# A change to a kernel

A Trainium2 kernel in raw Bass. Each change is traced through the code before it is run; then its result is given, and at the end why.

## The inputs

From the reference program:

~~~python
kernel_name = 'mk_prb_d2_jaxref_r8_92b0a2'
~~~

The reference program's inputs, by name, type and shape:

~~~text
L0_attn_x: float32 [1, 2048, 128]
L0_attn_norm_weight: float32 [128]
L0_attn_Wk: float32 [64, 128]
L0_attn_Wv: float32 [128, 128]
L0_attn_Wq: float32 [64, 128]
L0_attn_eta: float32 [64]
L0_attn_Wout: float32 [128, 128]
L0_ffn_w_gate: float32 [128, 16]
L0_ffn_w_noise: float32 [128, 16]
L0_ffn_W1: float32 [16, 128, 256]
L0_ffn_b1: float32 [16, 256]
L0_ffn_W2: float32 [16, 256, 128]
L0_ffn_b2: float32 [16, 128]
L1_attn_wq: float32 [1, 128, 128]
L1_attn_wk: float32 [1, 128, 128]
L1_attn_wv: float32 [1, 128, 128]
L1_attn_wo: float32 [128, 128]
L1_ffn_w1_w: float32 [512, 128]
L1_ffn_w1_s: float32 [512]
L1_ffn_w2_w: float32 [512, 128]
L1_ffn_w2_s: float32 [512]
L1_ffn_h1_w: float32 [512, 512]
L1_ffn_h1_s: float32 [512]
L1_ffn_h2_w: float32 [512, 512]
L1_ffn_h2_s: float32 [512]
L1_ffn_w3_w: float32 [128, 512]
L1_ffn_w3_s: float32 [128]
~~~

## The kernel

This version passes the check below. Parts that the changes do not touch are left out, as marked.

~~~python
from contextlib import ExitStack
import numpy as np
import concourse.bass as bass
from concourse import mybir
ALU = mybir.AluOpType
ACT = mybir.ActivationFunctionType
AX = mybir.AxisListType
F32 = mybir.dt.float32
I32 = mybir.dt.int32
F16, BF16 = mybir.dt.float16, mybir.dt.bfloat16
P = 128
T, D = 2048, 128
NT = T // P
F = 64
HALF = 16
S = T // HALF
L = 2 * HALF
W = S
LAST = S - 2
SH = S // 2
N = float(F * D)
BANK = 512
EPS_LN, EPS_RMS, ETA_MIN = 1e-5, 1e-6, 1e-6
# ... lines 24 to 31 left out
LIMIT = 2.0 ** 15
C_ID, C_CAUSAL, C_ONES, C_END = 0, 128, 256, 384
PAD = 30
RW = PAD + L + 4
R_G, R_T, R_Q, R_CD, R_D, R_C, R_R, R_B, R_S, R_P, R_E = 0, 1, 2, 5, 6, 9, 10, 13, 14, 15, 16
SCAN = R_E + 1
# ... lines 38 to 47 stand in the diff
def shape_constants():
    c = np.zeros((P, C_END), np.float32)
    i = np.arange(P)
    c[:, C_ID:C_ID + P] = np.eye(P)
    c[:, C_CAUSAL:C_CAUSAL + P] = np.where(i[None, :] > i[:, None], -1e30, 0.0)
    c[:, C_ONES:C_ONES + P] = 1.0
    return c
class Order:
    def __init__(self, engine, semaphore):
        self.engine, self.semaphore, self.n, self.offset = engine, semaphore, 0, 0
    def did(self, instruction):
        instruction.then_inc(self.semaphore, 1)
        self.n += 1
        return self.n
    def need(self, n):
        self.engine.wait_ge(self.semaphore, n + self.offset)
def program(nc, a, out):
    with ExitStack() as ctx:
# ... lines 66 to 72 left out
        con = sb("con", [P, C_END])
        ident = con[:, C_ID:C_ID + P]
        ones = con[:, C_ONES:C_ONES + P]
# ... lines 76 to 85 left out
        st = sb("st", [P, NT, 6])
        mv = sb("mv", [P, NT, 2])
        lnt = sb("lnt", [P, 7, NT])
# ... lines 89 to 127 left out
        lane = take(10 * L).rearrange("p (r t) -> p r t", t=L)
        VB, MM, KD, FD, M2, MR, MZ, WJ, T0, T1 = range(10)
# ... lines 130 to 133 left out
        AL = take(2 * L).rearrange("p (j k) -> p j k", k=2)
        sc = take(7)
        rh, bound, agree = sc[:, 0:2], sc[:, 2:3], sc[:, 3:4]
        gcol, negm, rhb = sc[0:L, 4:5], sc[0:L, 5:6], sc[:, 6:7]
        wts, c0, c1 = take(L), take(HALF), take(L)
        U_LAST, UW, WM = (take(F)[0:L] for _ in range(3))
# ... lines 140 to 165 left out
        ident_b, causal_b = (second(P // 2).bitcast(BF16) for _ in range(2))
        qT1, kT1 = second(T), second(T)
        V1 = second(T).rearrange("p (n e) -> p n e", n=NT)
# ... lines 169 to 196 left out
        PS = ctx.enter_context(nc.psum_tensor("PS", [P, 8, BANK], F32))
# ... lines 198 to 211 left out
        xnt_done, xnt_act, eh_done, eh_act = (sem(n) for n in ("xnt_done", "xnt_act", "eh_done", "eh_act"))
        q_done, qphi_act, q_ready = sem("q_done"), sem("qphi_act"), sem("q_ready")
        last_done, last_act, mrow_ready = (sem(n) for n in ("last_done", "last_act", "mrow_ready"))
# ... lines 215 to 217 left out
        gcol_done, rh_ready, rhb_done, rhb_act, uw_ready, mw_done, mw_act = (
            sem(n) for n in ("gcol_done", "rh_ready", "rhb_done", "rhb_act", "uw_ready", "mw_done", "mw_act"))
        c0_ready, shift_done, agree_ready, count_done, flag_set = (sem(n) for n in ("c0_ready", "shift_done", "agree_ready", "count_done", "flag_set"))
        ao_done, x1_ready = sem("ao_done"), sem("x1_ready")
        token_ready, state_ready, pred_done, d2_ready, ss_done, s_ready = (
            sem(n) for n in ("token_ready", "state_ready", "pred_done", "d2_ready", "ss_done", "s_ready"))
        rows_ready, sum_done, sq_rows_ready, sq_done, var_s_ready, sd_s_ready = (
            sem(n) for n in ("rows_ready", "sum_done", "sq_rows_ready", "sq_done", "var_s_ready", "sd_s_ready"))
        gmt_done, gmt_act, gmw_done, gmw_act = (sem(n) for n in ("gmt_done", "gmt_act", "gmw_done", "gmw_act"))
        tab_in, small_in, h_in = sem("tab_in"), sem("small_in"), [sem(f"h_in{i}") for i in range(2)]
        var2_ready, sd2_ready, shift_ready, xn2_act, xn2_dve, xt2_done, xt2_act = (
            sem(n) for n in ("var2_ready", "sd2_ready", "shift_ready", "xn2_act", "xn2_dve", "xt2_done", "xt2_act"))
        wvo_done, wvo_act, turn_done, skip_done, skip_act, rope_dve, turned_dve, turned_pool = (
            sem(n) for n in ("wvo_done", "wvo_act", "turn_done", "skip_done", "skip_act", "rope_dve", "turned_dve", "turned_pool"))
        v1_done, v1_act = sem("v1_done"), sem("v1_act")
# ... lines 233 to 237 left out
        scales_ready, mask_act = sem("scales_ready"), sem("mask_act")
# ... lines 239 to 244 left out
        def bank(b, rows=P, cols=BANK):
            return PS[0:rows, b, 0:cols]
# ... lines 247 to 274 left out
        def values_in(engine, ch):
            engine.wait_ge(vt_act, min(ch, 1) + 1)
            if ch >= 2:
                engine.wait_ge(vt_dve, ch - 1)
# ... lines 279 to 310 left out
        def general_path(engine, run):
            engine.wait_ge(flag_set, 1)
            agreed = engine.value_load(flag[0:1, 0:1], min_val=0, max_val=1)
            with engine.If(agreed == 0):
                run()
# ... lines 316 to 321 left out
        def _(pe):
            mm, tr = nc.tensor.matmul, nc.tensor.transpose
            def keep_warm(n, b):
                for _ in range(n):
                    mm(PS[:, b, :], warm[:, 0:P], warm[:, :], start=True, stop=True)
            pe.wait_ge(warm_set, 1)
            keep_warm(9, 7)
            pe.wait_ge(x_in[1], 16)
            keep_warm(4, 7)
            pe.wait_ge(var_ready, 1)
            keep_warm(3, 7)
            pe.wait_ge(early_in, 16 * 4)
            def turned_in(h):
                for n in range(8 * h, 8 * h + 8):
                    pe.wait_ge(xr_ready, n + 1)
                    i = tr(PS[:, n // 4, (n % 4) * P:(n % 4 + 1) * P], XR[:, n, :], ident)
                    if n % 4 == 3:
                        i.then_inc(xrt_done, 1)
            def values(ch):
                (pe.wait_ge(xrt_act, ch + 1) if ch < 3 else pe.wait_ge(xrt_dve, 1))
                mm(bank(ch), wvT[:, :], xrT[:, ch * BANK:(ch + 1) * BANK], start=True, stop=True).then_inc(v_done, 1)
            def keys(g):
                for h in range(2):
                    ch = 2 * g + h
                    i = mm(PS[F * h:F * h + F, 4 + g, :], wkT[:, :], xrT[:, ch * BANK:(ch + 1) * BANK], start=True, stop=True)
# ... lines 347 to 392 left out
            for b, (r0, cnt) in enumerate(LANE_RUNS):
                for r in range(r0, r0 + cnt):
                    i = tr(PS[0:W, b, (r - r0) * 3 * L:(r - r0 + 1) * 3 * L], G[0:3 * L, (r - 1) % (HALF + 1), 0:W], ident[0:3 * L, 0:3 * L])
                i.then_inc(lanes_done, 1)
            pe.wait_ge(late_in, 32)
            for b in range(2):
                for hf in range(2):
                    ch = 2 * b + hf
                    i = mm(PS[64 * hf:64 * hf + F, 4 + b, :], wqT[:, :], xrT[:, ch * BANK:(ch + 1) * BANK], start=True, stop=True)
            i.then_inc(q_done, 1)
            pe.wait_ge(xn_ready, NT)
            for n in range(NT):
                if n % 4 == 0:
                    pe.wait_ge(lanes_act, n // 4 + 1)
                i = tr(PS[:, n // 4, (n % 4) * P:(n % 4 + 1) * P], xn[:, n, :], ident)
                if n % 4 == 3:
                    i.then_inc(xnt_done, 1)
            tr(PS[0:L, 7, 0:F], KU[F:P, SH - 2, 1, :], con[F:P, C_ID + F:C_ID + P])
# ... lines 411 to 423 stand in the diff
                b = BEHIND_BANK[k]
                if k == 0:
                    pe.wait_ge(tables_ready, 1)
                if k == 2:
                    pe.wait_ge(sb_ready, 1)
# ... lines 429 to 435 left out
                elif k == 2:
# ... lines 437 to 447 left out
            for j in range(FAR):
                pe.wait_ge(fp_ready, j + 1)
                mm(PS[:, FAR_BANK, j * HALF:(L - 1) * HALF], ident, FPf[j % N_FP][:, 0:(L - 1 - j) * HALF], start=(j == 0), stop=(j == FAR - 1)).then_inc(far_done, 1)
# ... lines 451 to 456 left out
            def expert_output(c):
                whole = PS[:, c, :]
                mm(whole, ident, x[:, 4 * c:4 * c + 4, :].rearrange("p n d -> p (n d)"), start=True, stop=False)
                mm(whole, ident, xn[:, 4 * c:4 * c + 4, :].rearrange("p n d -> p (n d)"), start=False, stop=False)
                mm(whole, con[0:1, C_ONES:C_ONES + P], b2e[0:1, :].unsqueeze(1).broadcast_to([1, 4, D]), start=False, stop=False)
# ... lines 462 to 464 left out
            def memory_output(two, first, end):
                for k in range(first, end):
                    for c in (2 * two, 2 * two + 1):
                        h0 = F * (c % 2)
                        i = mm(PS[:, c, k * P:(k + 1) * P], QT[h0:h0 + F, (4 * two + k) * P:(4 * two + k + 1) * P], MW[h0:h0 + F, :], start=False, stop=(k == 3))
                        if k == 3:
                            i.then_inc(ao_done, 1)
            for j in range(FAR + 1, L):
# ... lines 473 to 495 stand in the diff
                    pe.wait_ge(token_ready, t + 1)
                    mm(PS[:, 4, 0:1], MS, kt, start=True, stop=True)
                    mm(PS[:, 5, 0:D], ones, DIAG, start=True, stop=True).then_inc(pred_done, 1)
                    pe.wait_ge(d2_ready, t + 1)
                    mm(PS[:, 6, 0:1], ones, d2, start=True, stop=True).then_inc(ss_done, 1)
# ... lines 501 to 505 left out
                tr(PS[:, 4, 0:F], MS, con[0:F, C_ID:C_ID + F]).then_inc(gmt_done, 1)
                pe.wait_ge(gmt_act, 1)
                mm(PS[0:F, 7, 0:D], MT, woutT[:, :], start=True, stop=True).then_inc(gmw_done, 1)
                pe.wait_ge(gmw_act, 2)
                for c in range(4):
                    expert_output(c)
                for two in range(2):
# ... lines 513 to 522 stand in the diff
            def normed(c):
                b = 4 * ((c + 1) % 2)
                pe.wait_ge(xn2_act, 2 * c + 2)
                pe.wait_ge(xn2_dve, 2 * c + 2)
                if c >= 2:
                    pe.wait_ge(xt2_act, c - 1)
                for n in range(4 * c, 4 * c + 4):
                    i = tr(PS[:, b, (n % 4) * P:(n % 4 + 1) * P], xn[:, n, :], ident)
                i.then_inc(xt2_done, 1)
            def projected(c):
                b = 4 * ((c + 1) % 2)
                xc = xT[:, c * BANK:(c + 1) * BANK]
                pe.wait_ge(xt2_act, c + 1)
                if c >= 2:
                    pe.wait_ge(rope_dve, 2 * c - 2)
                mm(bank(b + 2), wturn, xc, start=True, stop=True).then_inc(turn_done, 1)
                mm(bank(b + 3), wswap, xc, start=True, stop=True).then_inc(turn_done, 1)
# ... lines 540 to 543 left out
                mm(bank(b + 1), wskip, xc, start=True, stop=True).then_inc(skip_done, 1)
            def values(c):
                b = (4, 0, 5, 1)[c]
                pe.wait_ge(*((xt2_act, c + 3) if c < 2 else (skip_act, 2 * c + 2)))
                for n in range(4 * c, 4 * c + 4):
                    i = mm(PS[:, b, (n % 4) * P:(n % 4 + 1) * P], xT[:, n * P:(n + 1) * P], WVO, start=True, stop=True)
                i.then_inc(v1_done, 1)
# ... lines 551 to 572 left out
            def scores(t):
                if t % 4 == 0:
# ... lines 575 to 577 left out
                    pe.wait_ge(v1_act, max(t // 4 + 1, 2))
                if t == 0:
                    pe.wait_ge(mask_act, 2)
                if t == FULL:
                    pe.wait_ge(hA_ready, PER * FULL)
                for gi, c, cnt in groups_of(t):
# ... lines 584 to 588 left out
                    if last:
                        i = mm(PS[:, k, (cnt - 1) * P:cnt * P], ident_b, causal_b, start=False, stop=True)
                    i.then_inc(s_done, 1)
            def turn_round(t, gi, c, cnt):
# ... lines 593 to 595 left out
                for b in range(c, c + cnt):
                    i = tr(PS[:, 4 + gi % 2, (b - c) * P:(b - c + 1) * P], Pr[t % 2][:, b * P:(b + 1) * P], ident)
                i.then_inc(pt_done, 1)
            def weighted(t, gi, c, cnt):
# ... lines 600 to 602 left out
                for b in range(c, c + cnt):
                    i = mm(PS[:, 7, (t % 4) * D:(t % 4 + 1) * D], PT[t % 2][:, b * P:(b + 1) * P], V1[:, b, :], start=(b == 0), stop=(b == t))
                if c + cnt > t:
                    i.then_inc(pv_done, 1)
            for t in range(NT + 1):
# ... lines 608 to 612 left out
                if t < NT:
                    if t == 0:
                        pe.wait_ge(skip_act, 8)
                        pe.wait_ge(rope_dve, 8)
                        pe.wait_ge(v1_act, 4)
# ... lines 618 to 630 left out
            for layer, (wH, wL, sH, sL, done, read) in enumerate(((h1H, h1L, hAH, hAL, g1_done, g1_act), (h2H, h2L, hBH, hBL, g2_done, g2_act))):
                for ch in range(4):
                    cols = slice(ch * BANK, (ch + 1) * BANK)
                    (pe.wait_ge(low_ready, 4 * ch + 4) if layer else pe.wait_ge(gate_low, NU // 4 * (ch + 1)))
                    for m in range(HT4):
                        u = 4 * ch + m
                        if u >= 8:
                            pe.wait_ge(read, u - 7)
                        elif layer:
                            pe.wait_ge(g1_act, 8 + u + 1)
                        for k in range(HT4):
                            mm(bank(u % 8), wH[:, k, m * P:(m + 1) * P], sH[:, k, cols], start=(k == 0), stop=False)
                            i = mm(bank(u % 8), wL[:, k, m * P:(m + 1) * P], sL[:, k, cols], start=False, stop=(k == HT4 - 1))
                        i.then_inc(done, 1)
            for n in range(NT):
# ... lines 646 to 649 left out
                if n == 12:
                    pe.wait_ge(fits_ready, 1)
                    mm(PS[0:1, 7, 0:1], fits, con[:, C_ONES:C_ONES + 1], start=True, stop=True).then_inc(fits_done, 1)
# ... lines 653 to 658 left out
            def network():
                pe.wait_ge(gw_in, 32)
                pe.wait_ge(out_ready, 4)
                with pe.Fori(0, 4) as c:
                    xc = xT[:, bass.ds(c * BANK, BANK)]
                    for m in range(HT4):
                        mm(bank(m), w1T[:, m * P:(m + 1) * P], xc, start=True, stop=True)
                        mm(bank(4 + m), w2T[:, m * P:(m + 1) * P], xc, start=True, stop=True).then_inc(gz_done, 1)
                    for b0, w, src in ((0, h1G, gA), (4, h2G, gB)):
                        (pe.wait_ge(ga_ready, c * HT4 + HT4) if b0 == 0 else pe.wait_ge(gb_ready, c * 2 * HT4 + HT4))
                        for m in range(HT4):
                            for k in range(HT4):
                                i = mm(bank(b0 + m), w[:, k, m * P:(m + 1) * P], src[:, k, :], start=(k == 0), stop=(k == HT4 - 1))
# ... lines 672 to 680 left out
        def _(act):
            f = nc.scalar.activation
            o = Order(act, act_order)
            act.dma_start(con[:], a["shape_constants"]).then_inc(early_in, 16)
            act.dma_start(wkT[:], a["WkT"]).then_inc(early_in, 16)
            act.dma_start(wvT[:], a["WvT"]).then_inc(early_in, 16)
            def deviations_in(h):
                act.wait_ge(var_ready, h + 1)
                f(lnt[:, 0:2, 8 * h:8 * h + 8], lnt[:, 0:2, 8 * h:8 * h + 8], ACT.Sqrt).then_inc(sd_ready, 1)
            def values_out(ch):
                act.wait_ge(v_done, ch + 1)
                f(VT[:, ch * BANK:(ch + 1) * BANK], bank(ch), ACT.Copy).then_inc(vt_act, 1)
            def values_gram(r):
                b, s0, cnt = V_RUNS[r]
                act.wait_ge(vgram_done, r + 1)
                f(G[2 * L:3 * L, :, s0:s0 + cnt].rearrange("p j s -> p s j"), PS[0:L, b, 0:cnt * (HALF + 1)].rearrange("p (s j) -> p s j", s=cnt),
                  ACT.Copy).then_inc(vgram_act, 1)
            deviations_in(0)
            act.wait_ge(early_in, 16 * 4)
            for b in range(2):
                act.wait_ge(xrt_done, b + 1)
                f(xrT[:, b * BANK:(b + 1) * BANK], bank(b), ACT.Copy, scale=normw[:, 0:1]).then_inc(xrt_act, 1)
# ... lines 703 to 706 left out
            def keys(g):
                act.wait_ge(k_done, g + 1)
                e = KE[:, g * BANK:(g + 1) * BANK]
                o.need(o.did(f(e, bank(4 + g), ACT.Relu, scale=-1.0)))
                f(e, e, ACT.Exp, scale=-1.0).then_inc(kphi_act, 1)
            def scaled_keys(g):
                c0, c1 = K2 * g, K2 * (g + 1)
# ... lines 714 to 716 left out
                f(KU[:, c0:c1, 1, 0:HALF], KU[:, c0:c1, 0, 0:HALF], ACT.Copy, scale=etac[:, 0:1]).then_inc(ku_act, 1)
                f(KU[:, c0:c1 - 1, 1, HALF:L], KU[:, c0 + 1:c1, 0, 0:HALF], ACT.Copy, scale=etac[:, 0:1]).then_inc(ku_act, 1)
            def next_keys(h, g):
                c = K2 * (g + h)
                h0, h1 = slice(F * h, F * h + F), slice(F * (1 - h), F * (1 - h) + F)
                f(KU[h0, K2 * (g + 1) - 1, 0, HALF:L], KU[h1, c, 0, 0:HALF], ACT.Copy).then_inc(ku_act, 1)
                f(KU[h0, K2 * (g + 1) - 1, 1, HALF:L], KU[h1, c, 0, 0:HALF], ACT.Copy, scale=etac[h1, 0:1]).then_inc(ku_act, 1)
            def keys_gram(r):
                act.wait_ge(gram_done, r + 1)
                for h in range(2):
                    i = f(*gram_lanes(r, h), ACT.Copy)
# ... lines 728 to 730 left out
            f(xrT[:, 2 * BANK:3 * BANK], bank(2), ACT.Copy, scale=normw[:, 0:1]).then_inc(xrt_act, 1)
# ... lines 732 to 744 left out
            for b, (r0, cnt) in enumerate(LANE_RUNS):
                act.wait_ge(lanes_done, b + 1)
                f(CC[:, 0:3, r0:r0 + cnt, :], PS[0:W, b, 0:cnt * 3 * L].rearrange("p (j q t) -> p q j t", q=3, t=L), ACT.Copy).then_inc(lanes_act, 1)
            zq = PS[:, 4:6, :].rearrange("p b c -> p (b c)")
            act.wait_ge(q_done, 1)
            f(QT, zq, ACT.Relu).then_inc(qphi_act, 1)
            n = o.did(f(QE, zq, ACT.Relu, scale=-1.0))
            o.need(n)
            f(QE, QE, ACT.Exp, scale=-1.0).then_inc(qphi_act, 1)
            def surprise(j):
                return SG[:, j, 0:R_E].rearrange("p (r k) -> p r k", k=4)[:, :, 1:4]
            act.wait_ge(set_once, SET)
            act.wait_ge(lanes_act, 1)
            f(surprise(0), CC[:, 2, 1, 0:1].unsqueeze(2).broadcast_to([W, 4, 3]), ACT.Sqrt).then_inc(g_ready, 1)
# ... lines 759 to 770 stand in the diff
            act.wait_ge(moe_in, 64)
            for u in range(8 - EH_LATE):
                hidden(u // 4, u % 4)
            def behind(k):
                act.wait_ge(behind_done, k + 1)
                b = BEHIND_BANK[k]
                if k < 2:
                    j0, j1 = ((0, 10), (10, HALF))[k]
                    f(Cr[:, HALF + j0:HALF + j1, 1:4, HALF:L], PS[:, b, 0:(j1 - j0) * 3 * HALF].rearrange("p (j r c) -> p j r c", r=3, c=HALF), ACT.Copy).then_inc(behind_act, 1)
                elif k == 2:
                    n = HALF * HALF
                    f(CC[:, 0, HALF + 1:L + 1, HALF:L], PS[:, b, 0:n].rearrange("p (j t) -> p j t", t=HALF), ACT.Copy).then_inc(behind_act, 1)
                    f(ST[:, R_G, PAD + HALF:PAD + L], PS[:, b, n:n + HALF], ACT.Copy).then_inc(behind_act, 1)
                    f(ST[:, R_CD:R_B + 1:4, PAD + HALF:PAD + L], PS[:, b, n + HALF:n + 4 * HALF].rearrange("p (r t) -> p r t", r=3), ACT.Copy).then_inc(behind_act, 1)
                    f(VS[:, :, HALF:L], PS[:, b, n + 4 * HALF:n + 6 * HALF].rearrange("p (r t) -> p r t", r=2), ACT.Copy).then_inc(behind_act, 1)
                else:
                    n0 = BANK * (k - 3)
                    n1 = min(n0 + BANK, NEAR)
                    f(OJN[1][:, n0:n1], PS[:, b, 0:n1 - n0], ACT.Copy).then_inc(behind_act, 1)
            for j in range(L):
# ... lines 791 to 795 left out
                if j < L - 1:
                    f(ST[:, R_E, PAD + j + 1:PAD + j + 2], of_scan(R_E), ACT.Copy, scale=EPS_LN)
                    act.wait_ge(alpha_ready, j + 1)
                    act.wait_ge(h_ready, j + 1)
                    f(surprise(j + 1), HS[:, j + 1:j + 2].unsqueeze(2).broadcast_to([W, 4, 3]), ACT.Sqrt,
                      scale=of_scan(R_D), bias=AL[:, j, 1:2]).then_inc(g_ready, 1)
                if j < EH_LATE:
                    hidden((8 - EH_LATE + j) // 4, (8 - EH_LATE + j) % 4)
                if j == SB_AT:
                    act.wait_ge(b_ready, 1)
                    f(SB[:, 0:HALF], lane[:, T0, 0:HALF], ACT.Sqrt).then_inc(sb_ready, 1)
                for k in BEHIND_AT.get(j - 1, ()):
                    behind(k)
                if j == FAR:
                    act.wait_ge(far_done, FAR)
                    f(Y[:, FAR:L - 1, HALF:L], PS[:, FAR_BANK, FAR * HALF:(L - 1) * HALF].rearrange("p (l t) -> p l t", t=HALF), ACT.Copy).then_inc(far_act, 1)
            act.wait_ge(wvo_done, 1)
            f(WVO, PS[:, 7, 0:D], ACT.Copy).then_inc(wvo_act, 1)
            act.wait_ge(rhb_done, 1)
            f(rhb, PS[:, 6, HALF:HALF + 1], ACT.Copy).then_inc(rhb_act, 1)
            act.wait_ge(mw_done, 1)
            act.wait_ge(rhb_act, 1)
            for h0 in (0, F):
                f(MW[h0:h0 + F, :], PS[0:F, 7, 0:D], ACT.Copy, scale=rhb[0:F, :]).then_inc(mw_act, 1)
            def general():
                with act.Fori(0, T) as t:
                    act.wait_ge(ss_done, t + 1)
                    f(sp_, PS[:, 6, 0:1], ACT.Sqrt).then_inc(s_ready, 1)
                    act.wait_ge(var_s_ready, t + 1)
                    f(sd, var, ACT.Sqrt).then_inc(sd_s_ready, 1)
                act.wait_ge(gmt_done, 1)
                f(MT, PS[:, 4, 0:F], ACT.Copy).then_inc(gmt_act, 1)
                act.wait_ge(gmw_done, 1)
# ... lines 829 to 835 stand in the diff
                f(x[:, 4 * b:4 * b + 4, :].rearrange("p n d -> p (n d)"), bank(b), ACT.Copy).then_inc(x1_ready, 1)
            def deviations(c):
                piece = slice(4 * c, 4 * c + 4)
                act.wait_ge(var2_ready, c + 1)
                f(lnt[:, 1, piece], lnt[:, 0, piece], ACT.Sqrt).then_inc(sd2_ready, 1)
            def normed(c):
                act.wait_ge(x1_ready, max(c + 1, 2))
                act.wait_ge(shift_ready, c + 1)
                for n in range(4 * c, 4 * c + 2):
                    f(xn[:, n, :], x[:, n, :], ACT.Identity, scale=lnt[:, 1, n:n + 1], bias=lnt[:, 6, n:n + 1]).then_inc(xn2_act, 1)
            def transposed(c):
                act.wait_ge(xt2_done, c + 1)
                f(xT[:, c * BANK:(c + 1) * BANK], bank(4 * ((c + 1) % 2)), ACT.Copy).then_inc(xt2_act, 1)
            def high(c):
                f(xH[:, c * BANK:(c + 1) * BANK], xT[:, c * BANK:(c + 1) * BANK], ACT.Copy).then_inc(xh_act, 1)
            first_block(1)
            deviations(0)
            first_block(0)
            normed(0)
            first_block(2)
            deviations(1)
            transposed(0)
            first_block(3)
# ... lines 859 to 866 stand in the diff
            for c in range(4):
                b = 4 * ((c + 1) % 2)
                cols = slice(c * BANK, (c + 1) * BANK)
                act.wait_ge(skip_done, c + 1)
                f(qT1[0:ROT, cols], PS[0:ROT, b + 1, :], ACT.Copy).then_inc(skip_act, 1)
# ... lines 872 to 884 stand in the diff
                act.wait_ge(z_done, u + 1)
                if u == 0:
                    act.wait_ge(scales_ready, 2)
                if u >= 3:
                    act.wait_ge(hA_ready, u - 2)
                f(TH[u % 3], PS[:, GATE_BANK[u], 0:ZC], ACT.Tanh, scale=s1h[:, u % HT4:u % HT4 + 1]).then_inc(tanh_ready, 1)
            def weights(i):
# ... lines 892 to 901 left out
                if i >= 2:
# ... lines 903 to 905 left out
                    f(wH, w, ACT.Copy).then_inc(w16_ready, 1)
                    f(wL, w, ACT.Copy, scale=1.0 / LOW).then_inc(w16_ready, 1)
            def turned_back(t):
                for gi, c, cnt in groups_of(t):
                    act.wait_ge(pt_done, gi + 1)
                    f(PT[t % 2][:, c * P:(c + cnt) * P], PS[:, 4 + gi % 2, 0:cnt * P], ACT.Copy).then_inc(pt_act, 1)
                    yield
            for t in range(NT + 1):
# ... lines 914 to 918 left out
                if t < NT:
# ... lines 920 to 922 left out
                    for k, (gi, c, cnt) in enumerate(groups_of(t)):
                        if k >= 1:
                            next(copies, None)
                        f(Pr[t % 2][:, c * P:(c + cnt) * P], PS[:, SCORE_BANK[gi], 0:cnt * P], ACT.Exp,
                          scale=1.0 / D, bias=nbs[:, t:t + 1], accum_out=rsums[:, gi:gi + 1]).then_inc(p_ready, 1)
                for _ in copies:
                    pass
                for u in GATE_EARLY[t]:
                    if u < ACT_HIGH:
                        act.wait_ge(hA_ready, u + 1)
                        f(hAH[:, u % HT4, u // HT4 * ZC:(u // HT4 + 1) * ZC], ZA[u % NZ], ACT.Copy).then_inc(gate_high, 1)
# ... lines 934 to 937 left out
            for layer, (s_, done, read) in enumerate(((sh1, g1_done, g1_act), (sh2, g2_done, g2_act))):
# ... lines 939 to 941 left out
                for u in range(4 * HT4):
                    piece = 4 * HT4 * layer + u
                    act.wait_ge(done, u + 1)
                    high = (hBH, hAH)[layer][:, u % HT4, u // HT4 * BANK:(u // HT4 + 1) * BANK]
                    if piece >= 4:
                        act.wait_ge(rest_ready, piece - 3)
                    f(FP[u % 4], bank(u % 8), ACT.Gelu, scale=s_[:, u % HT4:u % HT4 + 1])
                    f(high, bank(u % 8), ACT.Gelu, scale=s_[:, u % HT4:u % HT4 + 1]).then_inc(read, 1)
            def network():
                with act.Fori(0, 4) as c:
                    for m in range(HT4):
                        act.wait_ge(gz_done, c * HT4 + m + 1)
                        f(gT[:, m, :], bank(m), ACT.Tanh, scale=s1h[:, m:m + 1]).then_inc(gt_ready, 1)
                    for i, (b0, dst, s_) in enumerate(((0, gB, sh1), (4, gC, sh2))):
                        for m in range(HT4):
                            act.wait_ge(gh_done, c * 2 * HT4 + i * HT4 + m + 1)
                            f(dst[:, m, :], bank(b0 + m), ACT.Gelu, scale=s_[:, m:m + 1]).then_inc(gb_ready, 1)
            network_general_path(act, network)
        @block.gpsimd
        def _(pool):
# ... lines 962 to 973 left out
            nc.gpsimd.memset(ST[:, R_E, PAD:PAD + 1], EPS_LN).then_inc(set_once, 1)
            for ch in range(4):
                values_in(pool, ch)
                nc.gpsimd.tensor_copy(VX[:, 32 * ch:32 * ch + 32, 0:HALF], VT[:, ch * BANK:(ch + 1) * BANK].rearrange("p (s i) -> p s i", i=HALF)).then_inc(vx_ready, 1)
            def low_part(low, value, high, rest, cols):
                o.need(o.did(tt(rest, value, high, ALU.subtract)))
# ... lines 980 to 987 left out
            for c in range(4):
                cols = slice(c * BANK, (c + 1) * BANK)
                pool.wait_ge(rope_dve, 2 * c + 2)
                tt(kT1[ROT:P, cols], TURN[c % 2][ROT:P, 0, :], TURN[c % 2][ROT:P, 1, :], ALU.add).then_inc(turned_pool, 1)
# ... lines 992 to 1022 left out
        def _(dve):
# ... lines 1024 to 1033 left out
            def variances_in(h):
# ... lines 1035 to 1039 left out
                v.tensor_scalar(lnt[:, 1, 8 * h:8 * h + 8], mv[:, 8 * h:8 * h + 8, 1], 1.0 + EPS_RMS, EPS_RMS * EPS_LN, ALU.mult, ALU.add).then_inc(var_ready, 1)
            def rms_normed(h):
# ... lines 1042 to 1044 left out
                for n in range(8 * h, 8 * h + 8):
                    v.tensor_scalar(XR[:, n, :], x[:, n, :], mv[:, n, 0:1], lnt[:, 1, n:n + 1], ALU.subtract, ALU.mult).then_inc(xr_ready, 1)
# ... lines 1047 to 1064 left out
            def values(ch):
                dve.wait_ge(v_done, ch + 1)
                v.tensor_copy(VT[:, ch * BANK:(ch + 1) * BANK], bank(ch)).then_inc(vt_dve, 1)
            def keys(g):
                c0, c1 = K2 * g, K2 * (g + 1)
                z = bank(4 + g).rearrange("p (c i) -> p c i", i=HALF)
                dve.wait_ge(kphi_act, g + 1)
                v.scalar_tensor_tensor(out=KU[:, c0:c1, 0, 0:HALF], in0=z, scalar=0.0, in1=KE[:, c0 * HALF:c1 * HALF].rearrange("p (c i) -> p c i", i=HALF),
                                       op0=ALU.max, op1=ALU.add).then_inc(k_ready, 1)
                if g == 0:
                    dve.wait_ge(early_in, 16 * 4)
                    dve.wait_ge(xrt_done, 4)
                    v.tensor_scalar(xrT[:, 3 * BANK:T], bank(3), normw[:, 0:1], None, ALU.mult).then_inc(xrt_dve, 1)
                dve.wait_ge(k_ready, g + 1)
                v.tensor_copy(KU[:, c0:c1 - 1, 0, HALF:L], KU[:, c0 + 1:c1, 0, 0:HALF]).then_inc(ku_ready, 1)
                for h in range(2):
                    h0 = slice(F * h, F * h + F)
                    v.tensor_scalar(UX[h0, c0:c1, h, 0:HALF], KU[h0, c0:c1, 0, 0:HALF], etac[h0, 0:1], None, ALU.mult).then_inc(ku_ready, 1)
# ... lines 1083 to 1086 left out
            for n in range(NT):
                v.tensor_scalar(xn[:, n, :], x[:, n, :], mv[:, n, 0:1], lnt[:, 0, n:n + 1], ALU.subtract, ALU.mult).then_inc(xn_ready, 1)
# ... lines 1089 to 1096 left out
            SQUARE = [W, HALF, L]
# ... lines 1098 to 1110 left out
            v.tensor_scalar(R[MM], R[FD], 1.0 / N, None, ALU.mult).then_inc(mrow_ready, 1)
# ... lines 1112 to 1130 left out
            did(v.scalar_tensor_tensor(out=Cr[:, 0:HALF, 1, 0:L - 1], in0=TA[:, :, 1:L], scalar=-2.0, in1=O2[:, :, 1:L], op0=ALU.mult, op1=ALU.add))
            need(bv)
            c1_ = did(v.scalar_tensor_tensor(out=Cr[:, 0:HALF, 3, :], in0=TB, scalar=2.0 / N, in1=O3, op0=ALU.mult, op1=ALU.add))
# ... lines 1134 to 1143 left out
            for j in range(HALF - 2):
                n = HALF - 2 - j
                sh = [W, n + 1, n]
                i = v.tensor_tensor(near(0, j), VC[:, j, j:HALF - 1].unsqueeze(2).broadcast_to(sh), aT[:, j, j + 2:HALF].unsqueeze(1).broadcast_to(sh), ALU.mult)
                (i.then_inc(near_ready, 1) if j == HALF - 3 else did(i))
            def far_shape(j):
                return [W, L - 1 - j, HALF]
# ... lines 1151 to 1157 left out
            for j in range(L):
# ... lines 1159 to 1171 left out
                v.tensor_tensor_scan(ST[:, R_P, c:c + 2 * SCAN - 1:2], SG[:, j, :], ST[:, :, PAD + j], 0.0, ALU.mult, ALU.add).then_inc(scan_ready, 1)
                if j == L - 1:
                    break
                if nb > 0:
                    tail = (j // HALF + 1) * HALF
                    later = Y[:, j:tail - 1, j + 2:tail]
                    added = did(v.scalar_tensor_tensor(out=later, in0=near(j // HALF, jb), scalar=sg, in1=later, op0=ALU.mult, op1=ALU.add))
                if FAR < j < HALF:
                    later = Y[:, j:L - 1, HALF:L]
                    added = did(v.scalar_tensor_tensor(out=later, in0=OJF[j - FAR], scalar=sg, in1=later, op0=ALU.mult, op1=ALU.add))
                if j == FAR:
                    ga = did(v.tensor_tensor(GA, aT[:, 0:FAR, HALF:L], SG[:, 0:FAR, 1:2].broadcast_to([W, FAR, HALF]), ALU.mult))
                dve.wait_ge(scan_ready, j + 1)
                alpha = did(v.scalar_tensor_tensor(out=AL[:, j, 0:1], in0=of_scan(R_R), scalar=of_scan(R_R), in1=of_scan(R_Q), op0=ALU.mult, op1=ALU.add))
# ... lines 1186 to 1193 left out
                v.scalar_tensor_tensor(out=AL[:, j, 1:2], in0=of_scan(R_E), scalar=VJ[:, j + 1:j + 2], in1=AL[:, j, 0:1], op0=ALU.mult, op1=ALU.add).then_inc(alpha_ready, 1)
                if j == FAR:
                    dve.wait_ge(far_act, 1)
                    later = Y[:, j:L - 1, HALF:L]
                    added = did(v.scalar_tensor_tensor(out=later, in0=OJF[j - FAR], scalar=sg, in1=later, op0=ALU.mult, op1=ALU.add))
# ... lines 1199 to 1202 left out
                    summed = did(v.tensor_reduce(ST[:, R_Q, PAD + HALF - 1:PAD + L - 1], GY.rearrange("p l t -> p t l"), AX.X, ALU.add))
# ... lines 1204 to 1208 left out
                formed = did(v.scalar_tensor_tensor(out=rows, in0=Cr[:, j, :, j + 1:L], scalar=sg, in1=rows, op0=ALU.mult, op1=ALU.add))
# ... lines 1210 to 1215 left out
                if Q_AT <= j < Q_AT + 8:
                    if j == Q_AT:
                        dve.wait_ge(qphi_act, 2)
                    part = slice((j - Q_AT) * P, (j - Q_AT + 1) * P)
                    v.tensor_tensor(QT[:, part], QT[:, part], QE[:, part], ALU.add).then_inc(q_ready, 1)
            dve.wait_ge(gcol_done, 1)
            dve.wait_ge(last_act, 4)
            did(v.tensor_copy(gcol, PS[0:L, 5, 0:1]))
# ... lines 1224 to 1234 stand in the diff
            did(v.tensor_tensor(c1[0:W - 1, HALF:L], c1[0:W - 1, HALF:L], PS[0:W - 1, 5, HALF:2 * HALF], ALU.subtract))
            last()
            did(v.tensor_reduce(bound, c1, AX.X, ALU.add, apply_absolute_value=True))
            last()
            v.tensor_scalar(agree, bound, TOLERANCE, None, ALU.is_le).then_inc(agree_ready, 1)
            dve.wait_ge(count_done, 1)
            v.tensor_scalar(flag[:, :], PS[0:1, 5, 1:2], W - 1.5, None, ALU.is_ge).then_inc(flag_set, 1)
            def general():
                lo = Order(dve, loop_order)
                for g in range(2):
                    for h in range(2):
                        ch = 2 * g + h
                        lo.did(v.tensor_copy(KF[:, ch * BANK:(ch + 1) * BANK].rearrange("p (c i) -> p c i", i=HALF), KU[F * h:F * h + F, K2 * g:K2 * (g + 1), 0, 0:HALF]))
                v.memset(MS, 0.0).then_inc(state_ready, 1)
                lo.need(lo.n)
                n0 = lo.n
                per = 8
                with dve.Fori(0, T) as t:
                    lo.offset = t * per
                    dve.wait_ge(state_ready, t + 1)
                    lo.did(v.tensor_copy(vt, VT[:, bass.ds(t, 1)]))
                    n = lo.did(v.tensor_copy(kt, KF[:, bass.ds(t, 1)]))
                    lo.need(n)
                    v.tensor_scalar(DIAG, ident, vt, None, ALU.mult).then_inc(token_ready, 1)
                    dve.wait_ge(pred_done, t + 1)
                    n = lo.did(v.tensor_tensor(dv_, vt, PS[:, 4, 0:1], ALU.subtract))
                    lo.need(n)
                    v.tensor_tensor(d2, dv_, dv_, ALU.mult).then_inc(d2_ready, 1)
                    dve.wait_ge(s_ready, t + 1)
                    n = lo.did(v.scalar_tensor_tensor(out=su, in0=kt, scalar=sp_[0:F, :], in1=etac[0:F, :], op0=ALU.mult, op1=ALU.mult))
                    lo.need(n)
                    n = lo.did(v.scalar_tensor_tensor(out=MS, in0=PS[0:F, 5, 0:D], scalar=su, in1=MS, op0=ALU.mult, op1=ALU.add))
                    lo.need(n)
                    v.tensor_reduce(rs, MS, AX.X, ALU.add).then_inc(rows_ready, 1)
                    dve.wait_ge(sum_done, t + 1)
                    n = lo.did(v.tensor_scalar(mean, PS[0:F, 7, 0:1], 1.0 / N, None, ALU.mult))
                    lo.need(n)
                    n = lo.did(v.tensor_scalar(MS, MS, mean, None, ALU.subtract))
                    lo.need(n)
                    v.tensor_tensor_reduce(out=MQ, in0=MS, in1=MS, scale=1.0, scalar=0.0, op0=ALU.mult, op1=ALU.add, accum_out=r2).then_inc(sq_rows_ready, 1)
                    dve.wait_ge(sq_done, t + 1)
                    v.tensor_scalar(var, PS[0:F, 7, 1:2], 1.0 / N, EPS_LN, ALU.mult, ALU.add).then_inc(var_s_ready, 1)
                    dve.wait_ge(sd_s_ready, t + 1)
                    n = lo.did(v.reciprocal(rinv_, sd))
# ... lines 1279 to 1299 stand in the diff
                    did(v.bn_stats(st[:, n, :], x[:, n, :]))
            def variances(c):
                need(o.n)
                for n in range(4 * c, 4 * c + 4):
                    did(v.bn_aggr(mv[:, n, :], st[:, n, :]))
                need(o.n)
                v.tensor_scalar(lnt[:, 0, 4 * c:4 * c + 4], mv[:, 4 * c:4 * c + 4, 1], EPS_LN, None, ALU.add).then_inc(var2_ready, 1)
            def shifts(c):
                piece = slice(4 * c, 4 * c + 4)
                dve.wait_ge(sd2_ready, c + 1)
                need(did(v.reciprocal(lnt[:, 1, piece], lnt[:, 1, piece])))
                v.scalar_tensor_tensor(out=lnt[:, 6, piece], in0=mv[:, piece, 0], scalar=-1.0, in1=lnt[:, 1, piece], op0=ALU.mult, op1=ALU.mult).then_inc(shift_ready, 1)
            def normed(c):
# ... lines 1313 to 1318 stand in the diff
                if c < 3:
                    statistics(c + 1)
                    variances(c + 1)
            dve.wait_ge(small_in, 16 * 13)
            v.tensor_scalar(s1h, s1, 0.5, None, ALU.mult).then_inc(scales_ready, 1)
            v.scalar_tensor_tensor(out=s12, in0=s1, scalar=0.5, in1=s2, op0=ALU.mult, op1=ALU.mult).then_inc(scales_ready, 1)
            need(did(v.tensor_tensor(s12a, s1, s2, ALU.mult)))
            v.tensor_reduce(sums[:, 0:1], s12a, AX.X, ALU.add, apply_absolute_value=True).then_inc(sums_ready, 1)
            v.tensor_reduce(sums[:, 1:2], sh1, AX.X, ALU.add, apply_absolute_value=True).then_inc(sums_ready, 1)
            dve.wait_ge(tab_in, 32)
            for c in range(4):
                b = 4 * ((c + 1) % 2)
                cols = slice(c * BANK, (c + 1) * BANK)
                if c >= 2:
                    dve.wait_ge(turned_pool, c - 1)
                    dve.wait_ge(turned_dve, c - 1)
                dve.wait_ge(turn_done, 2 * c + 1)
                v.tensor_tensor(TURN[c % 2][:, 0, :], bank(b + 2), cosT[:, cols], ALU.mult).then_inc(rope_dve, 1)
                dve.wait_ge(turn_done, 2 * c + 2)
# ... lines 1338 to 1347 stand in the diff
                if u:
                    dve.wait_ge(hA_ready, u)
                if u >= NZ:
                    dve.wait_ge(gate_low, u - NZ + 1)
                need(did(v.scalar_tensor_tensor(out=ZG, in0=TH[u % 3], scalar=1.0, in1=PS[:, GATE_BANK[u], 0:ZC], op0=ALU.add, op1=ALU.mult)))
                v.scalar_tensor_tensor(out=ZA[u % NZ], in0=PS[:, GATE_BANK[u], ZC:2 * ZC], scalar=s12[:, m:m + 1], in1=ZG,
# ... lines 1354 to 1359 left out
            for t in range(NT + 1):
# ... lines 1361 to 1379 left out
                if t:
# ... lines 1381 to 1383 left out
                    if g1 > g0:
                        total = rsum[:, t - 1:t]
                        need(did(v.tensor_reduce(total, rsums[:, g0:g1 + 1], AX.X, ALU.add)))
                    need(did(v.reciprocal(rinv[:, t - 1:t], total)))
                    dve.wait_ge(pv_done, t)
                    v.scalar_tensor_tensor(out=x[:, t - 1, :], in0=PS[:, 7, ((t - 1) % 4) * D:((t - 1) % 4 + 1) * D], scalar=rinv[:, t - 1:t],
                                           in1=x[:, t - 1, :], op0=ALU.mult, op1=ALU.add).then_inc(pv_read, 1)
# ... lines 1391 to 1405 left out
            for piece in range(2 * 4 * HT4):
                ch, m = piece // HT4 % 4, piece % HT4
                high = (hBH, hAH)[piece // (4 * HT4)][:, m, ch * BANK:(ch + 1) * BANK]
# ... lines 1409 to 1411 left out
                v.tensor_tensor(RP[m], FP[m], high, ALU.subtract).then_inc(rest_ready, 1)
                dve.wait_ge(rest_ready, piece + 1)
                v.tensor_scalar((hBL, hAL)[piece // (4 * HT4)][:, m, ch * BANK:(ch + 1) * BANK], RP[m], LOW, None, ALU.mult).then_inc(low_ready, 1)
            for b in range(4):
# ... lines 1416 to 1420 left out
                need(did(v.tensor_tensor(w.rearrange("p (n e) -> p n e", n=4), bank(b).rearrange("p (n e) -> p n e", n=4),
                                         s3.unsqueeze(1).broadcast_to([P, 4, D]), ALU.mult)))
                xb = x[:, 4 * b:4 * b + 4, :].rearrange("p n d -> p (n d)")
                v.tensor_tensor(fin[:, 4 * b:4 * b + 4, :].rearrange("p n d -> p (n d)"), xb, w, ALU.add).then_inc(out_ready, 1)
            def network():
                xf, ff = x[:, :, :].rearrange("p n d -> p (n d)"), fin[:, :, :].rearrange("p n d -> p (n d)")
                dve.wait_ge(out_sem, 64)
                with dve.Fori(0, 4) as c:
                    for m in range(HT4):
                        dve.wait_ge(gt_ready, c * HT4 + m + 1)
                        v.scalar_tensor_tensor(out=gz[:, m, :], in0=gT[:, m, :], scalar=1.0, in1=bank(m), op0=ALU.add, op1=ALU.mult).then_inc(net_order, 1)
                        dve.wait_ge(net_order, c * (HT4 + 1) + m + 1)
                        v.scalar_tensor_tensor(out=gA[:, m, :], in0=bank(4 + m), scalar=s12[:, m:m + 1], in1=gz[:, m, :],
                                               op0=ALU.mult, op1=ALU.mult).then_inc(ga_ready, 1)
                    dve.wait_ge(gy_done, c + 1)
                    v.tensor_tensor(ysc[:, 0:BANK].rearrange("p (n e) -> p n e", n=4), bank(0).rearrange("p (n e) -> p n e", n=4),
                                    s3.unsqueeze(1).broadcast_to([P, 4, D]), ALU.mult).then_inc(net_order, 1)
                    dve.wait_ge(net_order, c * (HT4 + 1) + HT4 + 1)
                    v.tensor_tensor(ff[:, bass.ds(c * BANK, BANK)], xf[:, bass.ds(c * BANK, BANK)], ysc[:, 0:BANK], ALU.add).then_inc(gy_read, 1)
# ... lines 1440 to 1470 left out
~~~

## The check

Each version is built for the chip and then run in the instruction-level simulator with its race detector on. The run must end, and the outputs must be finite and agree with the reference within bounds. A version can fail by a data race, a semaphore race, a deadlock, NaN or inf, wrong values, a read of memory that it has not written, or a refusal by the build. The simulator fills memory that was never written with NaN and refuses most reads of bytes that still belong to an earlier tile.

## Change 1, to the kernel above

~~~diff
--- before.py
+++ after.py
@@ -38,10 +38,10 @@
 FAR = 13
 FAR_BANK = 4
 N_FP = 3
-EH_LATE = 6
+EH_LATE = 5
 SB_AT = 3
 Q_AT = 16
-EO_AT = (14, 18, 21, 25)
+EO_AT = (14, 17, 20, 24)
 SET = 13
 ACT_HIGH = 12
 WT_TILE = 9
@@ -411,13 +411,17 @@
             mm(PS[0:L, 7, F:F + D], VT[:, T - L:T], woutT[:, :], start=True, stop=True)
             mm(PS[0:L, 7, F + D:F + 2 * D], ones[:, 0:L], woutT[:, :], start=True, stop=True).then_inc(last_done, 1)
             pe.wait_ge(mrow_ready, 1)
-            mm(PS[0:L, 6, 0:1], lane[:, MM, :], con[:, C_ID + LAST:C_ID + LAST + 1], start=True, stop=True).then_inc(last_done, 1)
+            mm(PS[0:L, 7, F + 2 * D:F + 2 * D + 1], lane[:, MM, :], con[:, C_ID + LAST:C_ID + LAST + 1], start=True, stop=True).then_inc(last_done, 1)
+            keep_warm(8, 6)
             pe.wait_ge(moe_in, 64)
-            pe.wait_ge(xnt_act, 4)
-            pe.wait_ge(last_act, 4)
-            pe.wait_ge(qphi_act, 2)
             for h in range(2):
                 for ch in range(4):
+                    if h == 0:
+                        pe.wait_ge(xnt_act, ch + 1)
+                    if (h, ch) == (0, 0):
+                        pe.wait_ge(qphi_act, 2)
+                    if (h, ch) == (0, 3):
+                        pe.wait_ge(last_act, 4)
                     mm(bank((4, 0)[h] + ch), w1e[:, h * P:(h + 1) * P], xT[:, ch * BANK:(ch + 1) * BANK], start=True, stop=True).then_inc(eh_done, 1)
             def behind(k):
                 sh = con[:, C_ID + 1:C_ID + 1 + P]
@@ -473,23 +477,22 @@
                 pe.wait_ge(scan_ready, j + 1)
                 if j in EO_AT:
                     expert_output(EO_AT.index(j))
-                elif EO_AT[-1] + 2 < j < L - 1:
+                elif EO_AT[-1] + 2 < j < L - 2:
                     keep_warm(3, 4)
             pe.wait_ge(g_ready, L)
             mm(PS[0:L, 5, 0:1], SG[:, :, 1], con[:, C_ID + LAST:C_ID + LAST + 1], start=True, stop=True).then_inc(gcol_done, 1)
             keep_warm(1, 4)
             pe.wait_ge(rh_ready, 1)
             mm(PS[:, 6, HALF:HALF + 1], con[:, C_ID + LAST:C_ID + LAST + 1].broadcast_to([P, P]), rh[:, 1:2], start=True, stop=True).then_inc(rhb_done, 1)
+            pe.wait_ge(c0_ready, 1)
+            mm(PS[0:W - 1, 5, HALF:2 * HALF], con[0:W, C_ID + 1:C_ID + W], c0, start=True, stop=True).then_inc(shift_done, 1)
             pe.wait_ge(uw_ready, 2)
             pe.wait_ge(wvo_act, 1)
             mm(PS[0:F, 7, 0:D], UW, VW, start=True, stop=False)
             mm(PS[0:F, 7, 0:D], WM, WSUM, start=False, stop=True).then_inc(mw_done, 1)
-            pe.wait_ge(c0_ready, 1)
-            mm(PS[0:W - 1, 5, HALF:2 * HALF], con[0:W, C_ID + 1:C_ID + W], c0, start=True, stop=True).then_inc(shift_done, 1)
-            keep_warm(2, 4)
-            def agreed():
-                pe.wait_ge(agree_ready, 1)
-                mm(PS[0:1, 5, 1:2], agree[0:W - 1, :], con[0:W - 1, C_ONES:C_ONES + 1], start=True, stop=True).then_inc(count_done, 1)
+            keep_warm(1, 4)
+            pe.wait_ge(agree_ready, 1)
+            mm(PS[0:1, 5, 1:2], agree[0:W - 1, :], con[0:W - 1, C_ONES:C_ONES + 1], start=True, stop=True).then_inc(count_done, 1)
             def general():
                 with pe.Fori(0, T) as t:
                     pe.wait_ge(state_ready, t + 1)
@@ -513,10 +516,8 @@
                     memory_output(two, 0, 4)
             pe.wait_ge(mw_act, 2)
             pe.wait_ge(q_ready, 8)
-            memory_output(0, 0, 2)
-            agreed()
-            memory_output(0, 2, 4)
-            memory_output(1, 0, 4)
+            for two in range(2):
+                memory_output(two, 0, 4)
             keep_warm(4, 4)
             general_path(pe, general)
             keep_warm(2, 4)
@@ -759,12 +760,11 @@
             for ch in range(4):
                 act.wait_ge(xnt_done, ch + 1)
                 f(xT[:, ch * BANK:(ch + 1) * BANK], bank(ch), ACT.Copy).then_inc(xnt_act, 1)
-            act.wait_ge(last_done, 1)
+            act.wait_ge(last_done, 2)
             f(U_LAST, PS[0:L, 7, 0:F], ACT.Copy).then_inc(last_act, 1)
             f(VW, PS[0:L, 7, F:F + D], ACT.Copy).then_inc(last_act, 1)
             f(WSUM, PS[0:L, 7, F + D:F + 2 * D], ACT.Copy).then_inc(last_act, 1)
-            act.wait_ge(last_done, 2)
-            f(negm, PS[0:L, 6, 0:1], ACT.Copy, scale=-1.0).then_inc(last_act, 1)
+            f(negm, PS[0:L, 7, F + 2 * D:F + 2 * D + 1], ACT.Copy, scale=-1.0).then_inc(last_act, 1)
             def hidden(h, ch):
                 act.wait_ge(eh_done, 4 * h + ch + 1)
                 f(HT[:, h, ch * BANK:(ch + 1) * BANK], bank((4, 0)[h] + ch), ACT.Relu, bias=b1e[:, h:h + 1]).then_inc(eh_act, 1)
@@ -829,7 +829,6 @@
                 for h0 in (0, F):
                     f(MW[h0:h0 + F, :], PS[0:F, 7, 0:D], ACT.Copy).then_inc(gmw_act, 1)
                 act.wait_ge(ao_done, 8)
-                act.wait_ge(var_s_ready, T + 1)
             general_path(act, general)
             def first_block(b):
                 act.wait_ge(ao_done, b + 1)
@@ -859,8 +858,8 @@
             normed(1)
             deviations(2)
             normed(2)
+            transposed(1)
             deviations(3)
-            transposed(1)
             normed(3)
             transposed(2)
             f(small[:, 38:39], lnt[:, 0, 12:13], ACT.Tanh)
@@ -872,13 +871,16 @@
                 f(kT1[0:ROT, cols], PS[ROT:P, b + 1, :], ACT.Copy).then_inc(skip_act, 1)
                 if c == 0:
                     transposed(3)
+                if c == 2:
+                    act.wait_ge(xt2_act, 1)
+                    high(0)
+                    f(ident_b, ident, ACT.Copy).then_inc(mask_act, 1)
+                    f(causal_b, con[:, C_CAUSAL:C_CAUSAL + P], ACT.Copy).then_inc(mask_act, 1)
+            act.wait_ge(v1_act, 2)
+            for c in range(2, 4):
+                act.wait_ge(v1_done, c + 1)
+                f(V1[:, 4 * c:4 * c + 4, :].rearrange("p n d -> p (n d)"), bank((4, 0, 5, 1)[c]), ACT.Copy).then_inc(v1_act, 1)
             act.wait_ge(xt2_act, 4)
-            high(0)
-            f(ident_b, ident, ACT.Copy).then_inc(mask_act, 1)
-            f(causal_b, con[:, C_CAUSAL:C_CAUSAL + P], ACT.Copy).then_inc(mask_act, 1)
-            for c in range(2):
-                act.wait_ge(v1_done, c + 1)
-                f(V1[:, 4 * c:4 * c + 4, :].rearrange("p n d -> p (n d)"), bank((4, 0)[c]), ACT.Copy).then_inc(v1_act, 1)
             for c in range(1, 4):
                 high(c)
             def tanh(u):
@@ -1224,11 +1226,11 @@
             dve.wait_ge(h_ready, L)
             v.reciprocal(rh, HS[:, HALF:L + 1:HALF]).then_inc(rh_ready, 1)
             last()
-            v.tensor_scalar(UW, U_LAST, gcol, None, ALU.mult).then_inc(uw_ready, 1)
-            v.tensor_scalar(WM, con[0:L, C_ONES:C_ONES + F], gcol, negm, ALU.mult, ALU.mult).then_inc(uw_ready, 1)
             dve.wait_ge(rh_ready, 1)
             dve.wait_ge(sb_ready, 1)
             v.scalar_tensor_tensor(out=c0, in0=SG[:, 0:HALF, 1], scalar=rh[:, 0:1], in1=SB[:, 0:HALF], op0=ALU.mult, op1=ALU.mult).then_inc(c0_ready, 1)
+            v.tensor_scalar(UW, U_LAST, gcol, None, ALU.mult).then_inc(uw_ready, 1)
+            v.tensor_scalar(WM, con[0:L, C_ONES:C_ONES + F], gcol, negm, ALU.mult, ALU.mult).then_inc(uw_ready, 1)
             cc = did(v.scalar_tensor_tensor(out=c1, in0=SG[:, :, 1], scalar=rh[:, 1:2], in1=SB, op0=ALU.mult, op1=ALU.mult))
             need(cc)
             dve.wait_ge(shift_done, 1)
@@ -1279,21 +1281,14 @@
                     lo.need(n)
                     v.tensor_scalar(MS, MS, rinv_, None, ALU.mult).then_inc(state_ready, 1)
                     assert lo.n == n0 + per
-                lo.offset = (T - 1) * per
                 dve.wait_ge(state_ready, T + 1)
                 dve.wait_ge(ao_done, 8)
-                first_variances(lo).then_inc(var_s_ready, 1)
-            def first_variances(order):
+            general_path(dve, general)
+            def first_variances():
+                dve.wait_ge(ao_done, 1)
                 for n in range(4):
-                    order.did(v.bn_stats(st[:, n, :], PS[:, 0, n * D:(n + 1) * D]))
-                order.need(order.n)
-                for n in range(4):
-                    order.did(v.bn_aggr(mv[:, n, :], st[:, n, :]))
-                order.need(order.n)
-                return v.tensor_scalar(lnt[:, 0, 0:4], mv[:, 0:4, 1], EPS_LN, None, ALU.add)
-            dve.wait_ge(ao_done, 1)
-            first_variances(o).then_inc(var2_ready, 1)
-            general_path(dve, general)
+                    did(v.bn_stats(st[:, n, :], PS[:, 0, n * D:(n + 1) * D]))
+                variances(0)
             def statistics(b):
                 dve.wait_ge(x1_ready, b if b == 1 else b + 1)
                 for n in range(4 * b, 4 * b + 4):
@@ -1313,6 +1308,7 @@
                 dve.wait_ge(x1_ready, max(c + 1, 2))
                 for n in range(4 * c + 2, 4 * c + 4):
                     v.tensor_scalar(xn[:, n, :], x[:, n, :], mv[:, n, 0:1], lnt[:, 1, n:n + 1], ALU.subtract, ALU.mult).then_inc(xn2_dve, 1)
+            first_variances()
             for c in range(4):
                 shifts(c)
                 normed(c)
@@ -1338,10 +1334,9 @@
                 v.tensor_tensor(TURN[c % 2][:, 1, :], bank(b + 3), sinT[:, cols], ALU.mult).then_inc(rope_dve, 1)
                 dve.wait_ge(rope_dve, 2 * c + 2)
                 v.tensor_tensor(qT1[ROT:P, cols], TURN[c % 2][0:ROT, 0, :], TURN[c % 2][0:ROT, 1, :], ALU.add).then_inc(turned_dve, 1)
-            dve.wait_ge(v1_act, 2)
-            for c in range(2, 4):
+            for c in range(2):
                 dve.wait_ge(v1_done, c + 1)
-                v.tensor_copy(V1[:, 4 * c:4 * c + 4, :].rearrange("p n d -> p (n d)"), bank((4, 0, 5, 1)[c])).then_inc(v1_act, 1)
+                v.tensor_copy(V1[:, 4 * c:4 * c + 4, :].rearrange("p n d -> p (n d)"), bank((4, 0)[c])).then_inc(v1_act, 1)
             def gate(u):
                 m, c = u % HT4, u // HT4
                 dve.wait_ge(tanh_ready, u + 1)
~~~

### Trace

1. Hunks in order.
- Constants: `EH_LATE` 6→5, `EO_AT` (14,18,21,25)→(14,17,20,24).
- PE: the `lane[:, MM, :]` product moves from bank 6 column 0 to bank 7 column F+2D. `keep_warm(8, 6)` is added. The waits on `xnt_act`, `last_act`, `qphi_act` move inside the h/ch loop.
- PE: the warm range ends at j < L-2. The `shift_done` product moves ahead of `mw_done`, and the agree product follows `keep_warm(1, 4)`.
- PE: `memory_output` becomes a plain loop over `two`.
- ACT: one wait on `last_done` 2; `negm` reads bank 7.
- ACT general: the wait on `var_s_ready` T+1 goes.
- ACT: `transposed(1)` comes before `deviations(3)`.
- ACT: `high(0)` and the masks move into the skip loop at c==2; V1 pieces 2 and 3 now belong to ACT.
- DVE: `c0` comes before `UW` and `WM`; `first_variances` runs after `general_path`; V1 pieces 0 and 1 belong to DVE.

2. Bank 7 column: F+2D = 64+256 = 320, and one column ends at 321 of 512, so it fits. The product has start=True on partitions 0..31. The Trainium skill's PSUM page says a first matmul clears written bits over the bank and quadrant, not data, so U_LAST, VW and WSUM at columns 0..319 survive. They are complete groups that nothing accumulates onto afterwards.

3. Could ACT read bank 7 while PE writes column 320? PE increments `last_done` at the ones product (1) and at the MM product (2). ACT now has `act.wait_ge(last_done, 2)` before its first of four reads, so the collision that a wait for 1 would have left is shut out. The wait delays ACT until `mrow_ready`; the DVE line that increments it precedes its only printed wait on `last_act`, so no cycle shows.

4. `keep_warm(8, 6)` writes all of bank 6. Which reader might still be there? `negm` has left for bank 7. The q product uses banks 4 and 5, and xnt turns use 0..3. Earlier gram copies fill G, and the lane transposes before this point read G; their waits are in left-out lines. No printed line reads bank 6 in this interval. The next writer of bank 6 is PE itself at (h, ch) = (0, 2), in PE order.

5. The hidden products, by hand.
- (0,0): waits `xnt_act` 1 and `qphi_act` 2, bank 4. The second `qphi_act` follows the Exp, which follows the QE Relu by `o.need(n)`; both reads of `zq` (banks 4, 5) have ended.
- (0,1): `xnt_act` 2, bank 5. (0,2): 3, bank 6.
- (0,3): `xnt_act` 4 and `last_act` 4, bank 7, so all four ACT reads of bank 7 are over.
- (1,0..3): banks 0..3, whose last printed readers were the xT copies counted by `xnt_act` 4. Each operand chunk of xT is covered by its own count.

6. `EH_LATE` = 5: ACT runs u = 0,1,2 before the loop and u = 3..7 at j = 0..4, eight in all. ACT reaches each no later than before, relative to `behind`, so a wait on `eh_act` can only be met sooner. PE's eight `eh_done` increments depend on nothing in the j loop.

7. `EO_AT`: banks 1, 2, 3 are now written at j = 17, 20, 24. Does a `behind` copy still read one? BEHIND_BANK and BEHIND_AT are left out. What they feed, the second-half rows and OJN[1], is first needed around j = 16, and PE passes `scan_ready` 18 before bank 1. That points to their having ended, without proving it. Warm products start at j = 27 in bank 4, and the far copy from that bank was waited by DVE through `far_act` at j = 13, long before those scans.

8. The tail. DVE copies `gcol` from bank 5, then `rh`, then `last()`, then c0. PE writes bank 5 columns 16..31 after `c0_ready`. Is the gcol read over? `last()` is defined out of sight; its name and place say it waits the latest `did`, which is gcol, and UW already needed that same value. c0 itself waits `rh_ready` and `sb_ready`. DVE then issues UW, WM, c1 and waits `shift_done` 1, which PE produces before needing `uw_ready`, so no cycle arises. PE's mw products wait `uw_ready` 2 and `wvo_act`.

9. `agree_ready` follows c1's subtraction, the reduction and the compare on DVE; those need only `shift_done`. PE then writes bank 5 column 1, after DVE's last read of bank 5, and DVE reads it after `count_done`. `mw_act` comes from ACT after `mw_done` and `rhb_done`, both issued earlier. No hang there.

10. `first_variances` after the general path: it waits `ao_done` 1, reads bank 0, and `variances(0)` makes `var2_ready` 1. ACT's `first_block(1)` reads bank 1 meanwhile; `first_block(0)` follows `deviations(0)`, which waits `var2_ready` 1, so the two engines do not meet in bank 0. On the general path DVE waits `ao_done` 8 first, so statistics come from the rewritten block. The removed T+1 wait and its increment go together. `need(o.n)` separates bn_stats from bn_aggr and bn_aggr from the add. `statistics(1)` waits `x1_ready` 1, which is `first_block(1)`.

11. `transposed(1)` needs `xt2_done` 2, so `xn2_act` 4 and `xn2_dve` 4. ACT has issued normed(0) and normed(1) before; DVE's normed(1) needs `sd2_ready` 2 from `deviations(1)`, also earlier. Nothing in it needs `deviations(3)`. `projected(1)` writes banks 1..3 after `xt2_act` 2, which follows `first_block(3)` on ACT. The Tanh that reads lnt column 12 still comes after `deviations(3)`.

12. `high(0)` at c==2 reads xT chunk 0 after `xt2_act` 1, ACT's own transposed(0). Does xH or ident_b share bytes with something live? The layout is left out. transposed(3) at c==0 has already waited for `xt2_done` 4, so all xn readers in PE's turns are finished. Scores still wait `mask_act` 2.

13. V1: PE values write banks 4, 0, 5, 1. DVE copies the first two after `v1_done` 1 and 2, making `v1_act` 1 and 2; ACT waits `v1_act` 2 before it adds 3 and 4. Two engines increment, but never concurrently, so each count has one meaning. Scores' `v1_act` of at least 2 still means banks 4 and 0 are free. DVE reaches the copies after rope_dve 8, which needs turns, pool sums and PE; ACT's loop needs only `skip_done`. PE's values(2) waits `skip_act` 6 and values(3) waits 8, which ACT issues before blocking on V1. The copies are SBUF writes from PSUM by engines allowed there.

14. Weighing: no printed line gives a fault. The riskiest new access is the MM column in bank 7 beside ACT's reads, closed by `act.wait_ge(last_done, 2)`. What remains open is hidden layout, bank 6 before the warm products, and the behind banks; a fault there would be a data race. The forecast is that the version passes.

Verdict before the run: it passes the check (chance of passing: 80 in 100).

### Result

The version passed the check. It also gave the right result on a Trainium2 chip.

## Why change 1 passed

A near version failed with a data race:

~~~text
PsumBankConflict: PSUM bank conflict (core 0): Activation READ(PS) and the earlier PE WRITE(PS) both use PSUM bank 7, partitions 0-31, and nothing orders them: the earlier instruction is PE instruction #273 and engine Activation is only synchronized with PE instructions through #272.
Prior Instruction I-432 :  PE Matmult wait:S[mrow_ready]>=1 out=[dt.float32@PS_set+3904:[[4096, 32], [1, 1]]] in=[dt.float32@con_set+126:[[384, 128], [1, 1]], dt.float32@arena_set+37898:[[45000, 128], [1, 32]]] start_tensor_calc=True stop_tensor_calc=True tile_size=(128, 32) tile_position=(0, 0)  update:S[last_done]++1
[cut]
~~~

From that version to this one:

~~~diff
--- before.py
+++ after.py
@@ -42,5 +42,5 @@
 SB_AT = 3
 Q_AT = 16
-EO_AT = (14, 18, 21, 25)
+EO_AT = (14, 17, 20, 24)
 SET = 13
 ACT_HIGH = 12
@@ -761,9 +761,8 @@
                 act.wait_ge(xnt_done, ch + 1)
                 f(xT[:, ch * BANK:(ch + 1) * BANK], bank(ch), ACT.Copy).then_inc(xnt_act, 1)
-            act.wait_ge(last_done, 1)
+            act.wait_ge(last_done, 2)
             f(U_LAST, PS[0:L, 7, 0:F], ACT.Copy).then_inc(last_act, 1)
             f(VW, PS[0:L, 7, F:F + D], ACT.Copy).then_inc(last_act, 1)
             f(WSUM, PS[0:L, 7, F + D:F + 2 * D], ACT.Copy).then_inc(last_act, 1)
-            act.wait_ge(last_done, 2)
             f(negm, PS[0:L, 7, F + 2 * D:F + 2 * D + 1], ACT.Copy, scale=-1.0).then_inc(last_act, 1)
             def hidden(h, ch):
~~~

The place most likely to break is PSUM bank 7, partitions 0-31. The change moves the `lane[:, MM, :]` product from bank 6 to bank 7, column F + 2D = 320. ACT reads columns 0 to 319 of that bank and those partitions into `U_LAST`, `VW` and `WSUM`. The columns are disjoint, but the PSUM page says two engines collide by bank and quadrant, not by address.

`act.wait_ge(last_done, 2)` now stands before all four ACT reads, and the product makes the second increment. Nothing else writes bank 7 until PE has passed `pe.wait_ge(last_act, 4)` at (0, 3).

The near version waited for 1 there and for 2 only before `negm`. Its message names a PE write at PS+3904, which is 7·512 + 320, with `update:S[last_done]++1`. It is PE instruction #273, and Activation was ordered only through #272, likely the ones product that makes the first increment. The read is named only as Activation's; likely it is the `U_LAST` copy. The wait for 1 was enough in the original kernel because the product went to bank 6.

The deciding rule, bank and quadrant, comes from the skill page and the message agrees. The other differing hunk, `EO_AT`, has no part in the message. This version also gave the right result on the chip.

The trace in hindsight. Step 3 decided it: it named the bank 7 overlap and closed it with the wait for 2, and the near version's message shows exactly that fault when the wait is for 1. One clause of step 13 is false: ACT's loop does not need only `skip_done`, since at c == 0 it also runs `transposed(3)`, which waits `xt2_done` 4; that wait stands there before the change too. Steps 4, 7, 8 and 12 rested partly on left-out lines: earlier readers of bank 6, BEHIND_BANK and BEHIND_AT, the body of `last()`, and the layout of xH and ident_b. The pass settles, for the simulator's race detector on the path taken, the doubts over bank 6 and the behind banks. The chip's right result agrees but proves no ordering. The other side of the general path is likely not run.

To carry over. When a matmul output is moved into a PSUM bank that another engine is about to read, check that the reader's wait counts the moved product before its first read of that bank and quadrant, even where the columns are disjoint.
